# A change to a kernel

A Trainium2 kernel in raw Bass. Each change is traced through the code before it is run; then its result is given, and at the end why.

## The inputs

From the reference program:

~~~python
kernel_name = 'mk_decoder_postln_d2_seqx_r4_fa11b4'
~~~

The reference program's inputs, by name, type and shape:

~~~text
x: float32 [16, 256, 256]
ctx_512: float32 [16, 120, 128]
L0_attn_splat_centers: float32 [16, 16, 16]
L0_attn_splat_deltas: float32 [16, 16, 16]
L0_attn_splat_log_scales: float32 [16, 16]
L0_attn_splat_log_amplitudes: float32 [16, 16]
L0_attn_movement_scale: float32 []
L0_attn_temperature: float32 []
L0_attn_qkv_w: float32 [768, 256]
L0_attn_out_w: float32 [256, 256]
L0_xattn_Wq: float32 [256, 256]
L0_xattn_Wkv: float32 [512, 128]
L0_xattn_Wo: float32 [256, 256]
L0_ffn_router_w: float32 [256, 8]
L0_ffn_router_b: float32 [8]
L0_ffn_expert_w: float32 [8, 256, 256]
L0_ffn_expert_b: float32 [8, 256]
L1_attn_w_qkv: float32 [256, 768]
L1_attn_b_qkv: float32 [768]
L1_attn_w_out: float32 [256, 256]
L1_attn_b_out: float32 [256]
L1_xattn_ln1_g: float32 [256]
L1_xattn_ln1_b: float32 [256]
L1_xattn_ln2_g: float32 [256]
L1_xattn_ln2_b: float32 [256]
L1_xattn_a1_wq: float32 [16, 256, 32]
L1_xattn_a1_wk: float32 [16, 256, 32]
L1_xattn_a1_wv: float32 [16, 256, 32]
L1_xattn_a1_li1_w: float32 [512, 256]
L1_xattn_a1_li1_b: float32 [256]
L1_xattn_a1_lnx_g: float32 [256]
L1_xattn_a1_lnx_b: float32 [256]
L1_xattn_a1_lny_g: float32 [256]
L1_xattn_a1_lny_b: float32 [256]
L1_xattn_a1_ln3_g: float32 [256]
L1_xattn_a1_ln3_b: float32 [256]
L1_xattn_a1_li2_w: float32 [256, 1024]
L1_xattn_a1_li2_b: float32 [1024]
L1_xattn_a1_li3_w: float32 [1024, 256]
L1_xattn_a1_li3_b: float32 [256]
L1_xattn_a2_wq: float32 [16, 256, 32]
L1_xattn_a2_wk: float32 [16, 128, 32]
L1_xattn_a2_wv: float32 [16, 128, 32]
L1_xattn_a2_li1_w: float32 [512, 256]
L1_xattn_a2_li1_b: float32 [256]
L1_xattn_a2_lnx_g: float32 [256]
L1_xattn_a2_lnx_b: float32 [256]
L1_xattn_a2_lny_g: float32 [128]
L1_xattn_a2_lny_b: float32 [128]
L1_xattn_a2_ln3_g: float32 [256]
L1_xattn_a2_ln3_b: float32 [256]
L1_xattn_a2_li2_w: float32 [256, 1024]
L1_xattn_a2_li2_b: float32 [1024]
L1_xattn_a2_li3_w: float32 [1024, 256]
L1_xattn_a2_li3_b: float32 [256]
L1_ffn_expert_sel: float32 [16, 256]
L1_ffn_keys: float32 [16, 256, 64]
L1_ffn_values: float32 [16, 64, 256]
L1_ffn_route_scale: float32 [1]
~~~

## The kernel

This version passes the check below. Parts that the changes do not touch are left out, as marked.

~~~python
from contextlib import ExitStack
import concourse.bass as bass
from concourse import mybir
F32 = mybir.dt.float32
F16 = mybir.dt.float16
BF16 = mybir.dt.bfloat16
ALU = mybir.AluOpType
ACT = mybir.ActivationFunctionType
AX = mybir.AxisListType
P = 128
BATCH, TOK, DM, CTX_TOK, CTX_DIM = 16, 256, 256, 120, 128
LANES = 3
# ... lines 13 to 15 left out
KT = DM // P
EPS = 1e-5
EXPERTS, TOP_EXPERTS, TOP_DIM, TOP_K = 8, 16, 64, 4
HID = 1024
# ... lines 20 to 22 left out
PBUF = 4
PBUF32 = 2
MBUF = 4
W_SCALE = 64.0
P_LOG = 4.1588830833596715
PARTS = ((0, 0), (1, 0), (0, 1))
STAGING = 8
# ... lines 30 to 36 stand in the diff
class Attn:
    def __init__(self, name, dim, keys, scale, causal=False, keep_after=False, splat=False):
        self.name, self.dim, self.keys, self.scale = name, dim, keys, scale
        self.causal, self.keep_after, self.splat = causal, keep_after, splat
        self.tiles = HEADS * dim // P
        self.group = min(HEADS // 2, TOK // (dim + 1))
        self.key_tiles = [(0, min(keys, P))] + ([(P, keys - P)] if keys > P else [])
# ... lines 44 to 53 left out
class Counts:
# ... lines 55 to 65 left out
    def bank_of(self, engine, full):
        return (self.awaited[(str(engine.engine), full.num)] - 1) % RING
# ... lines 68 to 78 left out
LANE = {b: lane for _, b, lane in phase_order()}
PHASES = [(k, b) for k, b, _ in phase_order()]
# ... lines 81 to 92 left out
EARLY = {
# ... lines 94 to 98 left out
    TAIL: (("oT", 9), ("out", 11), ("out2", 12), ("xoT", 16), ("h0", 18), ("h1", 21), ("h2", 25), ("h3", 26), ("xT", 29), ("sel", 31)),
}
LATE = {
    0: (("xT", 2), ("q_raw", 4), ("q", 7), ("k_raw", 10), ("k", 15), ("v", 18)),
    1: (("xT", 2), ("q", 9), ("k", 10), ("v", 13)),
    2: (("xT", 1), ("q", 10), ("k", 13), ("v", 18)),
    3: (("xT", 4), ("q", 9), ("k", 14), ("v", 17)),
# ... lines 106 to 116 left out
    last = PHASE[k, b] - 1 if k < TAIL else first + 1
# ... lines 118 to 153 left out
def decoder(nc, io, out):
    with ExitStack() as ctx:
        def sb(name, shape, dt=F32):
            return ctx.enter_context(nc.sbuf_tensor(name, shape, dt))
        def semaphore(name):
            return ctx.enter_context(nc.semaphore(name))
        def pair(name, tiles, n, partitions=P):
            return sb(name, [partitions, 2, tiles, n], F16)
# ... lines 162 to 166 left out
        w_router = pair("w_router", KT, EXPERTS)
        w_exp = pair("w_exp", EXPERTS * KT, DM)
# ... lines 169 to 175 left out
        w_li2 = [pair(f"w_li2_{a}", KT, HID) for a in range(2)]
        w_li3 = [pair(f"w_li3_{a}", HID // P, DM) for a in range(2)]
        b_li2 = [sb(f"b_li2_{a}", [P, HID // P]) for a in range(2)]
        gx = [sb(f"gx{a}", [P, KT]) for a in range(2)]
        bx = [sb(f"bx{a}", [P, KT]) for a in range(2)]
        gy = [sb("gy0", [P, KT]), sb("gy1", [P, 1])]
        by = [sb("by0", [P, KT]), sb("by1", [P, 1])]
        g3 = [sb(f"g3{a}", [P, KT]) for a in range(2)]
        b3 = [sb(f"b3{a}", [P, KT]) for a in range(2)]
# ... lines 185 to 196 stand in the diff
        ident_h = sb("ident_h", [P, P], F16)
        mask_k = sb("mask_k", [P, P], BF16)
        block16 = sb("block16", [P, 8, 16])
        minus2c = sb("minus2c", [P, KT, P])
        zero_one = sb("zero_one", [P, 33], F16)
        inv_var = sb("inv_var", [P, KT])
# ... lines 203 to 205 left out
        minus_half = sb("minus_half", [P, 2 * NT])
        p_log = sb("p_log", [P, 1])
        pick_row = sb("pick_row", [GROW + 2, 2], F16)
# ... lines 209 to 214 left out
        q_ring, k_ring = (sb(f"{what}_ring", [96, SLOTS, PAIR, TOK], F16) for what in "qk")
        heads16 = {what: nc.dram_tensor(f"{what}_heads16", (2, 5, P, 2 * TOK), F16).ap() for what in "qk"}
        heads32 = {what: nc.dram_tensor(f"{what}_heads32", (2, 3, P, 4 * TOK), F16).ap() for what in "qk"}
# ... lines 218 to 220 left out
        tailT = pair("tailT", KT, TOK)
# ... lines 222 to 224 left out
        p32 = sb("p32", [P, PBUF32, NT * TOK])
        prob = sb("prob", [P, 2, PBUF, NT * TOK], F16)
        hidT = pair("hidT", 4, TOK)
        xT, yT, xoT = inT[:, :, 0:KT, :], inT[:, :, KT:2 * KT, :], oT[:, :, 0:KT, :]
        xs = o_tok[:, :, 0:DM]
        probm = sb("probm", [P, 2, MBUF, NT, P], F16)
        negm = sb("negm", [P, HEADS * NT], F16)
# ... lines 232 to 238 left out
        top8 = sb("top8", [P, NT, 8])
        mr = sb("mr", [P, NT, 24])
        nmax = sb("nmax", [P, NT])
        esum = sb("esum", [P, NT])
        ex = sb("ex", [P, NT, 16])
        gate = sb("gate", [P, NT])
# ... lines 245 to 251 stand in the diff
        ring_a, ring_v, o_bank = bank[0:3], bank[3:6], bank[6:8]
        w_ready = [semaphore("setup_loaded"), semaphore("rows_loaded")]
        w_count = [0] * 2
        staged = [semaphore(f"staged{b}") for b in range(STAGING)]
        high_made = semaphore("high_made")
        low_made = semaphore("low_made")
        s_const = semaphore("s_const")
        a_full, v_full, o_full = semaphore("a_full"), semaphore("v_full"), semaphore("o_full")
# ... lines 260 to 285 left out
        one, sent, upcoming, bank_of = counts.one, counts.sent, counts.upcoming, counts.bank_of
# ... lines 287 to 291 left out
        def spread_row(ap):
            return ap.rearrange("(a n) -> a n", a=1).broadcast_to([P, ap.shape[0]])
# ... lines 294 to 308 left out
        for w, name in ((w_qkv0, "qkv0"), (w_o0, "o0"), (w_q1, "q1"), (w_kv1, "kv1"), (w_o1, "o1"),
                        (w_router, "router")):
            add_weight(w, io[name])
        for n in range(EXPERTS):
            add_weight(w_exp, io["expert_w"][n], n * KT)
        for w, name in ((w_qkv2, "qkv2"), (w_o2, "o2")):
            add_weight(w, io[name])
        for a in range(2):
            for w, name in ((w_aq, f"wq{a}"), (w_ak, f"wk{a}"), (w_av, f"wv{a}"), (w_li1, f"li1_{a}"),
                            (w_li2, f"li2_{a}"), (w_li3, f"li3_{a}")):
                add_weight(w[a], io[name])
        for w, name in ((w_sel, "sel"), (w_keys, "keys"), (w_vals, "values")):
            add_weight(w, io[name])
        with nc.Block() as block:
            @block.sync
            def _(e):
                def stage(n):
                    _, src, tiles, cols = chunks[n]
# ... lines 327 to 329 left out
                needed = [
                    (cen[:, 0], io["centers"].rearrange("(t p) d -> p t d", p=P)),
                    (cen[:, 1], io["centers_t"].rearrange("(t p) d -> p t d", p=P)),
                    (dlt[:, 0], io["deltas"].rearrange("(t p) d -> p t d", p=P)),
                    (dlt[:, 1], io["deltas_t"].rearrange("(t p) d -> p t d", p=P)),
                    (s_small[:, 0:2], io["log_scales"]),
# ... lines 336 to 342 stand in the diff
                    for c, name in enumerate(("ln_g", "ln_b")):
                        needed.append((p32[GROW + a:GROW + a + 1, 0, c * DM:(c + 1) * DM],
                                       io[f"{name}{a}"].rearrange("(a n) -> a n", a=1)))
                needed_later = [(r_router[:, :], spread_row(io["router_b"])), (bq2[:, :], io["bqkv2"]),
                                (r_route[:, :], spread_row(io["route"]))]
                for a in range(2):
                    for dst, src in ((gx, "lnx_g"), (bx, "lnx_b"), (gy, "lny_g"), (by, "lny_b"),
                                     (g3, "ln3_g"), (b3, "ln3_b"), (b_li2, "li2_b")):
                        needed_later.append((dst[a][:, :], io[f"{src}{a}"]))
# ... lines 352 to 362 left out
                for what in "qk":
                    for buffer in range(2):
                        for plane in (3, 4):
                            e.dma_start(heads16[what][buffer, plane].rearrange("(p a) n -> p (a n)", a=4),
                                        hidT[0:32, :, :, :].rearrange("p a t n -> p (a t n)")).then_inc(zeros_stored, 16)
                for b in range(LANES):
                    e.wait_ge(low_made, len(chunks) - STAGING + LANE[b] + 1)
                    e.dma_start(x[LANE[b]][:, :, :], io["x"][b].rearrange("(t p) f -> p t f", p=P)).then_inc(
                        x_in[LANE[b]], 16)
                for b in range(LANES):
                    e.dma_start(cxT[LANE[b]], io["ctx_t"][b]).then_inc(c_in[LANE[b]], 16)
# ... lines 374 to 377 left out
            def _(e):
                g = nc.gpsimd
                made = [0]
                def step(instruction):
                    made[0] += 1
                    instruction.then_inc(s_const, 1)
                    e.wait_ge(s_const, made[0])
# ... lines 385 to 391 stand in the diff
                                         base=0, pattern=[[-1, P]], channel_multiplier=1))
                step(g.affine_select(out=mask_k[:, :], in_=mask_k[:, :], compare_op=ALU.is_ge, fill=NEG,
                                     base=0, pattern=[[1, P]], channel_multiplier=-1))
                step(g.affine_select(out=block16[:, :, :], in_=block16[:, :, :], compare_op=ALU.is_ge, fill=0.0,
# ... lines 396 to 406 stand in the diff
                for part in range(2):
                    for s in range(SETS):
                        step(g.memset(val[s][:, part, :, 32:33], 1.0 - part))
                step(g.memset(lg[:, :, 8:16], LOW))
                step(g.memset(lgv[:, :, :], LOW))
# ... lines 412 to 418 stand in the diff
            def _(e):
                for n, (parts, _, tiles, cols) in enumerate(chunks):
                    if n == STAGING:
                        e.wait_ge(w_ready[0], w_count[0])
                        nc.scalar.activation(s_small[:, 6:10], s_small[:, 0:4], ACT.Exp).then_inc(s_act, 1)
                        nc.scalar.activation(s_small[:, 10:11], s_small[:, 4:5], ACT.Exp, scale=-1.0
                                             ).then_inc(s_act, 1)
                    e.wait_ge(staged[place_of(n)], 16 * (n // STAGING + 1))
                    nc.scalar.activation(parts[:, 0], staging(n, tiles, cols), ACT.Copy, scale=W_SCALE
                                         ).then_inc(high_made, 1)
            @block.vector
            def _(e):
                v = nc.vector
                made = [0]
                def step(instruction):
                    made[0] += 1
                    instruction.then_inc(s_dv, 1)
                    e.wait_ge(s_dv, made[0])
                def constants():
                    e.wait_ge(s_const, n_const)
# ... lines 439 to 442 left out
                    step(v.tensor_tensor(s_small[:, 6:8], s_small[:, 6:8], s_small[:, 6:8], ALU.mult))
                    step(v.tensor_scalar(s_small[:, 6:8], s_small[:, 6:8], 1e-8, None, ALU.add))
                    step(v.reciprocal(s_small[:, 6:8], s_small[:, 6:8]))
                    step(v.tensor_scalar(inv_var[:, :], s_small[:, 6:8], -0.5, None, ALU.mult))
                    step(v.tensor_scalar(s_small[:, 10:11], s_small[:, 10:11], 1.0, None, ALU.add))
                    step(v.reciprocal(s_small[:, 10:11], s_small[:, 10:11]))
                    step(v.tensor_scalar(dlt[:, :, :, :], dlt[:, :, :, :], s_small[:, 10:11], 0.2, ALU.mult, ALU.mult))
                    step(v.tensor_tensor(cen[:, :, :, :], cen[:, :, :, :], dlt[:, :, :, :], ALU.add))
                    step(v.tensor_tensor(dlt[:, 0], cen[:, 0], cen[:, 0], ALU.mult))
                    step(v.tensor_reduce(w_bias[:, :], dlt[:, 0], AX.X, ALU.add))
                    step(v.tensor_tensor(w_bias[:, :], w_bias[:, :], inv_var[:, :], ALU.mult))
                    step(v.tensor_scalar(s_small[:, 5:6], s_small[:, 5:6], 0.1, 10.0, ALU.max, ALU.min))
                    step(v.reciprocal(s_small[:, 5:6], s_small[:, 5:6]))
                    step(v.tensor_scalar(k_scale[:, :], s_small[:, 8:10], s_small[:, 5:6], None, ALU.mult))
                    step(v.tensor_scalar(cen[:, 1], cen[:, 1], -2.0, None, ALU.mult))
                    for t in range(KT):
                        step(v.tensor_tensor(minus2c[:, t].rearrange("p (h s) -> p h s", s=16), block16[:, :, :],
                                             cen[:, 1, t:t + 1, :].broadcast_to([P, 8, 16]), ALU.mult))
                    step(v.tensor_scalar(b_rows[:, 0, :], p32[BROW:BROW + 5, 0, 0:DM], W_SCALE, None, ALU.mult))
                    step(v.scalar_tensor_tensor(b_rows[:, 1, :], p32[BROW:BROW + 5, 0, 0:DM], W_SCALE, b_rows[:, 0, :],
                                                ALU.mult, ALU.subtract))
                    step(v.tensor_scalar(pick_row[GROW:GROW + 2, :], ident_h[GROW:GROW + 2, GROW:GROW + 2], 1 / W_SCALE, None,
                                         ALU.mult))
# ... lines 466 to 473 stand in the diff
                        constants()
                    e.wait_ge(staged[place_of(n)], 16 * (n // STAGING + 1))
                    e.wait_ge(high_made, n + 1)
                    v.scalar_tensor_tensor(parts[:, 1], staging(n, tiles, cols), W_SCALE, parts[:, 0],
                                           ALU.mult, ALU.subtract).then_inc(low_made, 1)
        with nc.Block() as block:
# ... lines 480 to 494 left out
            def _(e):
                mm = nc.tensor.matmul
                releases = {"a": [], "v": []}
                times = {"act": 0, "dve": 0, "split": 0, "v": 0, "features": 0}
                def slot(which, *what, by="act"):
# ... lines 500 to 510 left out
                    return (ring_a if which == "a" else ring_v)[(len(taken) - 1) % RING]
                def to_raw(*what):
                    times["split"] += 1
                    ready[what] = split_done, times["split"]
                    raw_order.append(what)
                def product_of_banks(o, stationary, moving, halves, start):
                    for half, split_half in enumerate(halves):
                        if split_half is not None:
                            e.wait_ge(*was_split(*split_half))
                        for n in (2 * half, 2 * half + 1):
                            for a_, b_ in PARTS:
                                last = mm(o, stationary(a_, n), moving(b_, n), start=start and (n, a_, b_) == (0, 0, 0),
                                          stop=half == 1 and n == 3 and (a_, b_) == PARTS[-1])
                    return last
                def product(o, stationary, moving, n_in, more=False, start=True, low=None, x_moves=True):
                    highs = [(n, a_, b_) for n in range(n_in) for a_, b_ in ((0, 0), (1, 0) if x_moves else (0, 1))]
                    lows = [(n, 0, 1) if x_moves else (n, 1, 0) for n in range(n_in)]
                    for n, a_, b_ in highs:
                        mm(o, stationary(a_, n), moving(b_, n), start=start and (n, a_, b_) == (0, 0, 0), stop=False)
                    if low is not None:
                        e.wait_ge(*was_split(*low))
                    for n, a_, b_ in lows:
                        last = mm(o, stationary(a_, n), moving(b_, n), start=False, stop=n == n_in - 1 and not more)
                    return last
                def stream(ps, times):
                    for _ in range(times):
                        mm(ps[:, :], ident_h[:, :], w_exp[:, 0, 0:2, :].rearrange("p t n -> p (t n)"),
                           start=True, stop=True)
                def transposes(src, n_feat, *what, first=0, by="dve", after=None, meanwhile=0, normed=None):
# ... lines 540 to 553 left out
                    last.then_inc(a_full, one(a_full))
# ... lines 555 to 558 left out
                def feature_major(ws, col, tiles, src, n_in, n_tok, *what, by="act", low=None):
# ... lines 560 to 565 left out
                    for m in range(0, tiles, 2):
                        ps = slot("a", *what, by=by)
                        freed[(*what, m)] = freed[what]
                        for i in range(2):
                            c = col + (m + i) * P
                            last = product(ps[:, i * TOK:i * TOK + n_tok],
                                           lambda wp, n: ws[:, wp, n, c:c + P],
                                           lambda xp, n: src[:, xp, n, 0:n_tok], n_in,
                                           low=low if (m, i) == (0, 0) else None)
                        last.then_inc(a_full, one(a_full))
# ... lines 576 to 621 left out
                def exact_scores(pair):
                    for g in pair:
# ... lines 624 to 626 left out
                        for j, (k0, n) in enumerate(a.key_tiles):
                            i0 = j * P if a.causal else 0
                            mm(ps[0:n, j * TOK:j * TOK + TOK - i0], kk[:, k0:k0 + n], q[:, i0:TOK],
# ... lines 630 to 633 left out
                        if a.causal:
                            blocks = rows[:, :, 0:P]
                            mm(blocks, ident_h[:, :], mask_k[:, :].rearrange("p (a n) -> p a n", a=1
                                                                             ).broadcast_to([P, NT, P]),
                               start=False, stop=False)
                        for i in range(NT):
# ... lines 640 to 644 left out
                            moving = ident_h[:, :]
                            if a.causal and i == 0:
                                pass
                            else:
                                moving = moving.rearrange("p (a n) -> p a n", a=1).broadcast_to([P, times, P])
                            last = mm(o, negm[:, h * NT + i:h * NT + i + 1].broadcast_to([P, n]), moving,
                                      start=False, stop=i == NT - 1)
                        last.then_inc(a_full, one(a_full))
                    freed["ring", pair[0] // PAIR] = a_full, sent(a_full)
                def weighted_values(g):
# ... lines 655 to 665 left out
                    def pr(part, n, c):
                        return prob[0:n, part, g % PBUF, c:c + P]
                    for i in range(NT):
                        c = i * TOK + (h % a.group) * (D + 1)
                        o = o_bank[group % 2][:, c:c + D + 1]
                        if a.keep_after:
                            for part in range(2):
                                mm(o, pr(part, P, i * P), zero_one[:, :], start=part == 0, stop=False)
                            if i == 0:
                                for pp, vp in PARTS:
                                    mm(o, pr(pp, P, TOK), val[s][:, vp, HEADS + h, :], start=False, stop=False)
                            else:
                                for part in range(2):
                                    mm(o, pr(part, P, TOK + P), zero_one[:, :], start=False, stop=False)
                            for pp, vp in PARTS:
                                last = mm(o_bank[group % 2][:, c:c + D], probm[:, pp, g % MBUF, i, :],
# ... lines 682 to 685 left out
                        for j in js:
                            n = a.key_tiles[j][1]
                            c1 = j * TOK + i * P - (j * P if a.causal else 0)
                            for pp, vp in PARTS:
                                last = mm(o, pr(pp, n, c1), val[s][0:n, vp, j * HEADS + h, 32 - D:33],
                                          start=(j, pp, vp) == (0, 0, 0),
                                          stop=j == js[-1] and (pp, vp) == PARTS[-1])
                    if ends_group(a, h):
                        last.then_inc(o_full, one(o_full))
# ... lines 695 to 707 stand in the diff
                    ps = slot("v", "gain")
                    for part in range(2):
# ... lines 710 to 728 stand in the diff
                            yield
                    yield
                    token_major(w2, 0, DM, hidT, 4, token_tiles, "v", k0=4,
                                halves=[(name + "1", k, b, m) for m in (0, 2)])
                    yield
                def between_attentions(k, b):
                    s = LANE[b]
                    if k > 0:
# ... lines 737 to 747 left out
                        token_major(w_out, 0, DM, oT, a.tiles, token_tiles, "v",
                                    bias=(None, None, 0, 1, 2)[k - 1], low=("oT", k, b))
# ... lines 750 to 753 left out
                    if k == 2:
# ... lines 755 to 757 left out
                        token_major(w_router, 0, EXPERTS, xoT, KT, token_tiles, "v", low=("xT_e", k, b))
                        yield
                        gates_transposed(best_ready, k, b)
                        for n in range(EXPERTS):
                            if n in (1, 4):
                                yield
                            if n == 1:
                                e.wait_ge(*moved("gmT", k, b))
# ... lines 766 to 772 stand in the diff
                        yield
                    if k >= 4:
                        i = k - 4
                        to_xT(z[z_of(k, b)], zo_ready, "xoT", k, b, by="act")
                        yield
                        e.wait_ge(*has_high("xoT", k, b))
                        yield from hidden_layer(w_li2[i], w_li3[i], "hidden", k, b, xoT, hidT, bias=3 + i,
                                                low=("xoT", k, b))
                        if k == 4:
                            gain_rows(1)
                            yield
                    if k == 5:
                        to_xT(z[z_of(k, b)], z_ready[s], "xT", k, b)
                        yield
                        e.wait_ge(*has_high("xT", k, b))
                        token_major(w_sel, 0, TOP_EXPERTS, tailT, KT, token_tiles, "a", "sel", k, b, low=("xT", k, b))
                        yield
# ... lines 790 to 796 stand in the diff
                        e.wait_ge(x_in[s], 16 * loads_of(b))
                        to_xT(x[s], None, "xT", k, b)
                    elif k < 3:
                        to_xT(x[s], z_ready[s], "xT", k, b)
                    else:
                        to_xT(z[z_of(k, b)], z_ready[s], "xT", k, b, by="act")
                    if k == 4:
                        e.wait_ge(zc_ready, upcoming(e, zc_ready))
                        ps = slot("a", "yT", k, b)
                        nc.tensor.transpose(ps[:, 0:CTX_TOK], cx[s][0:CTX_TOK, 0:CTX_DIM],
                                            ident[0:CTX_TOK, 0:CTX_TOK]).then_inc(a_full, one(a_full))
                    yield
                    e.wait_ge(*has_high("xT", k, b))
                    w_q, col_q, w_k, col_k, w_v, col_v, y, n_in = (
                        (w_qkv0, 0, w_qkv0, DM, w_qkv0, 2 * DM, xT, KT),
                        (w_q1, 0, w_kv1, 0, w_kv1, DM, yT, 1),
                        (w_qkv2, 0, w_qkv2, DM, w_qkv2, 2 * DM, xT, KT),
                        (w_aq[0], 0, w_ak[0], 0, w_av[0], 0, yT, KT),
                        (w_aq[1], 0, w_ak[1], 0, w_av[1], 0, yT, 1))[k]
                    for what, w, col, source, n, tok in (("q", w_q, col_q, xT, KT, TOK),
                                                         ("k", w_k, col_k, y, n_in, a.keys)):
                        if a.splat:
                            feature_major(w, col, a.tiles, source, n, tok, what + "_raw", k, b,
                                          low=("xT", k, b) if what == "q" else None)
# ... lines 821 to 825 left out
                            for t in range(KT):
                                o = ps[:, t * TOK:(t + 1) * TOK]
                                mm(o, minus2c[:, t], raw[:, r0 + t, :], start=True, stop=False)
                                last = mm(o, block16[:, :, :].rearrange("p a b -> p (a b)"),
                                          raw[:, r0 + KT + t, :], start=False, stop=True)
                            last.then_inc(a_full, one(a_full))
                        else:
                            feature_major(w, col, a.tiles, source, n, tok, what, k, b,
                                          by="act" if a.causal else "dve", low=("xT", k, b) if what == "q" else None)
# ... lines 835 to 838 left out
                for _ in between[FIRST_CHAIN]:
# ... lines 840 to 853 left out
            def _(e):
# ... lines 855 to 862 left out
                def highs(*moves_of):
                    e.wait_ge(a_full, upcoming(e, a_full))
# ... lines 865 to 882 left out
                def next_features(xT, gain=None, offset=None):
# ... lines 884 to 887 left out
                    e.wait_ge(a_full, upcoming(e, a_full))
                    to_features(ring_a[bank_of(e, a_full)], xT, at, scaled(gain, offset)).then_inc(a_done, one(a_done))
                def raw_tiles(tiles, n_tok, high=None, bias=None):
                    at = next_half()
                    for m in range(0, tiles, 2):
                        e.wait_ge(a_full, upcoming(e, a_full))
# ... lines 894 to 896 left out
                        if high is not None:
                            outs.insert(0, high[:, 0, m:m + 2, 0:n_tok])
                        for dst in outs:
                            if bias is None:
                                last = act(dst, src, ACT.Copy, scale=1 / W_SCALE)
                            else:
                                for i in range(2):
                                    last = act(dst[:, i, :], src[:, i, :], ACT.Identity,
                                               bias=bias[:, m + i:m + i + 1], scale=1 / W_SCALE)
                        last.then_inc(a_done, one(a_done))
                def value_tiles(a, s):
                    cols = HEADS * a.dim
                    for group in ([a.key_tiles] if a.dim == 16 else [[t] for t in a.key_tiles]):
                        highs(*((val[s][0:n, 0, k0 // P * HEADS:(k0 // P + 1) * HEADS, 32 - a.dim:32],
                                 lambda ps, i=i, n=n: ps[0:n, i * cols:(i + 1) * cols].rearrange(
                                     "p (h d) -> p h d", d=a.dim), 1 / W_SCALE)
                                for i, (k0, n) in enumerate(group)))
                def exponentials(g):
                    a = ATTNS[ORDER[g][0]]
                    e.wait_ge(a_full, upcoming(e, a_full))
                    ps = ring_a[bank_of(e, a_full)]
# ... lines 918 to 921 left out
                    act(p32[0:n, g % PBUF32, 0:cols], ps[0:n, 0:cols], ACT.Exp, bias=p_log[0:n, :], scale=a.scale)
                    act(prob[0:n, 0, g % PBUF, 0:cols], ps[0:n, 0:cols], ACT.Exp, bias=p_log[0:n, :],
                        scale=a.scale).then_inc(a_done, one(a_done))
                def hidden_layer(k, name, function, bias=None):
                    for part in range(2):
                        at = next_half()
                        for m in range(0, 4, 2):
                            e.wait_ge(a_full, upcoming(e, a_full))
                            ps = ring_a[bank_of(e, a_full)]
                            if bias is None:
                                last = act(raw[:, at + m:at + m + 2, :], ps[:, :].rearrange("p (t n) -> p t n", t=2),
                                           function, scale=1 / W_SCALE)
                            else:
                                for i in range(2):
                                    f = part * 4 + m + i
                                    last = act(raw[:, at + m + i, :], ps[:, i * TOK:(i + 1) * TOK], function,
                                               bias=bias[:, f:f + 1], scale=1 / W_SCALE)
                            last.then_inc(a_done, one(a_done))
                        yield
                    yield
                def between_attentions(k, b):
                    s = PHASE[k, b] % SETS if k < TAIL else None
                    if k > 0:
                        a = ATTNS[k - 1]
                        if a.causal:
                            at = next_half()
                            e.wait_ge(a_full, upcoming(e, a_full))
                            ps = ring_a[bank_of(e, a_full)]
# ... lines 950 to 957 left out
                    if k == 2:
                        next_features(xoT)
                        yield
                        e.wait_ge(nmax_ready, upcoming(e, nmax_ready))
                        for t in range(NT):
                            last = act(ex[:, t, 0:EXPERTS], lg[:, t, 0:EXPERTS], ACT.Exp,
                                       bias=nmax[:, t:t + 1], accum_out=esum[:, t:t + 1])
# ... lines 965 to 971 stand in the diff
                        yield
                    if k >= 4:
                        i = k - 4
                        next_features(xoT, g3[i], b3[i])
                        yield
                        yield from hidden_layer(k, "h", ACT.Gelu, b_li2[i])
                        if k == 4:
                            yield
                    if k == 5:
                        next_features(tailT)
                        yield
                        e.wait_ge(a_full, upcoming(e, a_full))
                        act(ex[:, :, :], ring_a[bank_of(e, a_full)][:, 0:NT * TOP_EXPERTS].rearrange(
                            "p (t n) -> p t n", t=NT), ACT.Exp, scale=-1 / W_SCALE).then_inc(a_done, one(a_done))
                        yield
                        e.wait_ge(a_full, upcoming(e, a_full))
                        act(gmT[:, :, :], ring_a[bank_of(e, a_full)][0:16, :].rearrange("p (c n) -> p c n", c=2),
                            ACT.Copy).then_inc(a_done, one(a_done))
                        yield
                        yield from hidden_layer(k, "r", ACT.Relu)
                        return
                    a = ATTNS[k]
                    if k < 3:
                        next_features(xT)
                    else:
                        i = k - 3
                        at = next_half()
                        e.wait_ge(a_full, upcoming(e, a_full))
                        ps = ring_a[bank_of(e, a_full)]
                        if i == 0:
                            last = to_features(ps, inT, at, scaled(gx[i], bx[i]), scaled(gy[i], by[i]))
                        else:
                            last = to_features(ps, xT, at, scaled(gx[i], bx[i]))
                        last.then_inc(a_done, one(a_done))
                        if i == 1:
                            e.wait_ge(a_full, upcoming(e, a_full))
                            ps = ring_a[bank_of(e, a_full)]
                            for dst in (yT[:, 0, 0, 0:CTX_TOK], raw[:, at + 2, 0:CTX_TOK]):
                                last = act(dst, ps[:, 0:CTX_TOK], ACT.Identity, bias=by[i][:, 0:1],
# ... lines 1011 to 1013 left out
                    if a.splat:
                        for part in range(2):
# ... lines 1016 to 1018 left out
                            e.wait_ge(a_full, upcoming(e, a_full))
                            ps = ring_a[bank_of(e, a_full)]
                            for t in range(KT):
                                last = act(raw[:, at + t, :], ps[:, t * TOK:(t + 1) * TOK], ACT.Exp,
                                           bias=w_bias[:, t:t + 1], scale=inv_var[:, t:t + 1])
                            last.then_inc(a_done, one(a_done))
                            yield
                    else:
                        for what, n, bias in (("q", TOK, bq2[:, 0:2]), ("k", a.keys, bq2[:, 2:4])):
                            if stored_ahead(k, b, what) > 0:
                                e.wait_ge(stored, stored_ahead(k, b, what))
                            if a.causal:
                                raw_tiles(a.tiles, n, made[what], bias)
                            else:
                                for m in range(0, a.tiles, 2):
                                    highs((made[what][:, 0, m:m + 2, 0:n], lambda ps: two(ps)[:, :, 0:n], 1 / W_SCALE))
# ... lines 1035 to 1038 left out
                for _ in between[FIRST_CHAIN]:
# ... lines 1040 to 1049 left out
            def _(e):
# ... lines 1051 to 1055 left out
                def norm_begin(src, n=P, nt=NT, twice=False):
# ... lines 1057 to 1065 left out
                    if twice:
                        v.tensor_scalar(veps[i][0:n, nt:2 * nt], mv[i][0:n, 0:nt, 1], 1.0 + EPS, EPS * EPS,
                                        ALU.mult, ALU.add).then_inc(dve_step, one(dve_step))
# ... lines 1069 to 1071 left out
                def norm_end(number, src, dst, ready=dve_step, n=P, nt=NT):
                    i = (number - 1) % 2
                    e.wait_ge(rstd_ready, number)
                    for t in range(nt):
                        v.tensor_scalar(dst[0:n, t, :], src[0:n, t, :], mv[i][0:n, t, 0:1], rstd[i][0:n, t:t + 1],
                                        ALU.subtract, ALU.mult).then_inc(ready, one(ready))
                    e.wait_ge(ready, sent(ready))
                def norm_end_with_gain(number, src, dst, c=0):
# ... lines 1080 to 1084 left out
                    for t in range(NT):
                        v.scalar_tensor_tensor(dst[:, t, :], src[:, t, :], mv[i][:, t, 0:1], rows[:, 0:DM],
                                               ALU.subtract, ALU.mult).then_inc(dve_step, one(dve_step))
                    for t in range(NT):
                        e.wait_ge(dve_step, begun + 1 + t)
                        signal = dve_step if t < NT - 1 else v_done
                        v.scalar_tensor_tensor(dst[:, t, :], dst[:, t, :], rstd[i][:, c + t:c + t + 1], rows[:, DM:2 * DM],
                                               ALU.mult, ALU.add).then_inc(signal, one(signal))
# ... lines 1093 to 1096 left out
                def split(src, high, low, scale=None):
                    if scale is None:
                        v.tensor_copy(high, src).then_inc(dve_step, one(dve_step))
                        e.wait_ge(dve_step, sent(dve_step))
                        return v.tensor_tensor(low, src, high, ALU.subtract)
                    v.tensor_scalar(high, src, scale, None, ALU.mult).then_inc(dve_step, one(dve_step))
                    e.wait_ge(dve_step, sent(dve_step))
                    return v.scalar_tensor_tensor(low, src, scale, high, ALU.mult, ALU.subtract)
# ... lines 1105 to 1112 left out
                def next_bank():
                    e.wait_ge(high_ready, upcoming(e, high_ready))
                    return ring_a[low_banks[(counts.awaited[(str(e.engine), high_ready.num)]) - 1]]
                def split_xT(xT, *what):
                    lows(xT[:, 1], xT[:, 0])
                def split_heads(a, what, k, b):
                    n = a.keys if what == "k" else TOK
                    high, low = (made[what][:, part, 0:a.tiles, 0:n] for part in range(2))
# ... lines 1121 to 1186 left out
                def add_bank(dst, other, scale=1 / W_SCALE):
                    e.wait_ge(v_full, upcoming(e, v_full))
                    ps = ring_v[bank_of(e, v_full)][:, :].rearrange("p (t n) -> p t n", t=NT)
                    v.scalar_tensor_tensor(dst[:, :, :], ps, scale, other[:, :, :],
                                           ALU.mult, ALU.add).then_inc(v_done, one(v_done))
                    e.wait_ge(v_done, sent(v_done))
                def hidden_layer(name, k, b, hidT, dst, gated=False):
                    for part in range(2):
                        if part == 1:
                            add_bank(dst, dst)
                        at = 4 * (moves[0] % 2)
                        moves[0] += 1
                        for m in (0, 2):
                            e.wait_ge(*moved(name + str(part), k, b, m))
                            tiles = raw[:, at + m:at + m + 2, :]
                            if gated:
                                r = tiles.rearrange("p t n -> p (t n)")
                                e.wait_ge(v_full, upcoming(e, v_full))
                                v.tensor_tensor(r, ring_v[bank_of(e, v_full)][:, :], r, ALU.mult
                                                ).then_inc(v_done, one(v_done))
                                e.wait_ge(v_done, sent(v_done))
                            split(tiles, hidT[:, 0, m:m + 2, :], hidT[:, 1, m:m + 2, :]
                                  ).then_inc(split_done, one(split_done))
                        yield
                    add_bank(dst, dst)
                def choose_best():
                    e.wait_ge(v_full, upcoming(e, v_full))
                    v.scalar_tensor_tensor(
# ... lines 1215 to 1217 left out
                        ALU.mult, ALU.add).then_inc(v_done, one(v_done))
                    e.wait_ge(v_done, sent(v_done))
                    for t in range(NT):
                        v.max(top8[:, t], lg[:, t, 0:EXPERTS]).then_inc(dve_step, one(dve_step))
                    e.wait_ge(dve_step, sent(dve_step))
                    v.tensor_copy(lgv[:, :, 0:1], top8[:, :, 0:1]).then_inc(dve_step, one(dve_step))
                    v.tensor_scalar(nmax[:, :], top8[:, :, 0], -1.0, None, ALU.mult).then_inc(nmax_ready, one(nmax_ready))
# ... lines 1225 to 1228 left out
                    v.tensor_scalar(gm[:, :, 0:EXPERTS], mr[:, :, 0:EXPERTS], MARK, None, ALU.is_equal).then_inc(dve_step, one(dve_step))
# ... lines 1230 to 1232 left out
                    for t in range(NT):
                        v.tensor_scalar(gm[:, t, 0:EXPERTS], gm[:, t, 0:EXPERTS], gate[:, t:t + 1],
                                        None, ALU.mult).then_inc(dve_step, one(dve_step))
                    e.wait_ge(dve_step, sent(dve_step))
                    split(gm[:, :, :], gm_parts[:, 0], gm_parts[:, 1]).then_inc(best_ready, one(best_ready))
# ... lines 1238 to 1240 left out
                def choose_four(k, b):
# ... lines 1242 to 1258 left out
                    v.tensor_scalar(gate[:, :], gate[:, :], r_route[:, 0:1], None, ALU.mult).then_inc(dve_step, one(dve_step))
                    v.scalar_tensor_tensor(gm[:, :, :], mr[:, :, 0:16], 2.0, pe16[:, :, 0:16],
                                           ALU.is_equal, ALU.mult).then_inc(dve_step, one(dve_step))
# ... lines 1262 to 1266 left out
                    split(gm[:, :, :], gm_parts[:, 0], gm_parts[:, 1]).then_inc(four_ready, one(four_ready))
# ... lines 1268 to 1271 left out
                def between_attentions(k, b):
# ... lines 1273 to 1307 left out
                    if k == 2:
# ... lines 1309 to 1312 left out
                        for n in range(EXPERTS):
# ... lines 1314 to 1319 left out
                            for t in range(NT):
                                signal = dve_step if t < NT - 1 else v_done
                                v.scalar_tensor_tensor(x[s][:, t, :], ps[:, t * DM:(t + 1) * DM],
                                                       gmw[:, t, n:n + 1], x[s][:, t, :],
                                                       ALU.mult, ALU.add).then_inc(signal, one(signal))
# ... lines 1325 to 1383 left out
                    else:
                        at = next_half("yT", k, b)
                        low_part(xT[:, 1], raw[:, at:at + KT, :], xT[:, 0]).then_inc(dve_step, one(dve_step))
# ... lines 1387 to 1389 left out
                    for what in ("q", "k"):
                        if a.splat:
                            at = next_half(what + "_raw", k, b)
                            v.tensor_tensor(raw[:, at + KT:at + 2 * KT, :], raw[:, at:at + 2, :],
                                            raw[:, at:at + 2, :], ALU.mult).then_inc(split_done, one(split_done))
# ... lines 1395 to 1418 left out
            def _(e):
                g = nc.gpsimd
                def root(n=P, nt=NT, twice=False):
# ... lines 1422 to 1424 left out
                    g.tensor_tensor(rstd[i][0:n, 0:cols], veps[i][0:n, 0:cols],
                                    minus_half[0:n, 0:cols], ALU.pow).then_inc(rstd_ready, one(rstd_ready))
# ... lines 1427 to 1433 left out
                def masked_exponentials(n):
                    e.wait_ge(*low_made_of(n))
                    for part in range(2):
                        for t in range(NT):
                            c = t * TOK + t * P
                            last = g.affine_select(out=probm[:, part, n % MBUF, t, :],
                                                   in_=prob[:, part, n % PBUF, c:c + P],
                                                   compare_op=ALU.is_gt, fill=0.0, base=0,
                                                   pattern=[[-1, P]], channel_multiplier=1)
# ... lines 1443 to 1493 left out
            def _(e):
# ... lines 1495 to 1506 left out
                def fetch_ctx(b):
                    e.wait_ge(*was_split("xT", 1, b))
# ... lines 1509 to 1525 left out
                def fill(m):
# ... lines 1527 to 1616 left out
def kernel(**inputs):
# ... lines 1618 to 1623 left out
    io = {name: nc.dram_tensor(f"in_{name}", a.shape, _mybir.dt.from_np(a.dtype), kind="ExternalInput").ap()
# ... lines 1625 to 1629 left out
~~~

## The check

Each version is built for the chip and then run in the instruction-level simulator with its race detector on. The run must end, and the outputs must be finite and agree with the reference within bounds. A version can fail by a data race, a semaphore race, a deadlock, NaN or inf, wrong values, a read of memory that it has not written, or a refusal by the build. The simulator fills memory that was never written with NaN and refuses most reads of bytes that still belong to an earlier tile. The race detector takes semaphore waits and drains, with what follows from them, as order. Queue order serves between TensorE's matmuls and transposes, except in the row-tile case below; on another engine it does not order a compute instruction's write after an earlier compute instruction's read, whatever the distance. It also counts as data races, when nothing orders them, two engines on one PSUM bank and 32-partition quadrant, reads included; two matmuls from different row tiles of one tiling mode into one bank and quadrant; and two Pool instructions in which different Q7 cores both read or both write the same 16 partitions, the cores being counted from each operand's start partition. A wait on an engine's compute instruction covers its earlier compute instructions. Most reads of SBUF or PSUM bytes last written under another tensor's name are refused, padding included.

## Change 1, to the kernel above

~~~diff
--- before.py
+++ after.py
@@ -30,7 +30,7 @@
 SLOTS = 4
 PLANES = {"q": (0, 1, 0), "k": (0, 0, 1)}
 PAIR = 2
-BROW, GROW, EROW = 32, 64, 96
+BROW, GROW = 32, 64
 STREAM_NORM, STREAM_GATES, STREAM_HEADS, STREAM_ROWS = 0, 0, 0, 2
 EXACT_LAG = 2
 PV_LAG = 4
@@ -185,12 +185,11 @@
         w_sel = pair("w_sel", KT, TOP_EXPERTS)
         w_keys = pair("w_keys", KT, HID)
         w_vals = pair("w_vals", HID // P, DM)
-        small = sb("spread_and_rows", [EROW + 16, HID // P, P], F16)
-        spread = small[0:TOP_EXPERTS]
+        small = sb("gates_and_rows", [GROW + 2, 8, P], F16)
+        gmT = small[0:16, 0:4].rearrange("p (a c) n -> p a (c n)", a=2)
+        b_exp = small[0:EXPERTS, 4:8].rearrange("p (a c) n -> p a (c n)", a=2)
         b_rows = small[BROW:BROW + 5, 0:4].rearrange("p (a c) n -> p a (c n)", a=2)
         g_rows = small[GROW:GROW + 2, :].rearrange("p (a c) n -> p a (c n)", a=2)
-        b_exp = small[EROW:EROW + EXPERTS, 0:4].rearrange("p (a c) n -> p a (c n)", a=2)
-        gates_e = small[EROW:EROW + 16, 4:8].rearrange("p (a c) n -> p a (c n)", a=2)
         r_router = sb("r_router", [P, EXPERTS])
         r_route = sb("r_route", [P, 1])
         ident = sb("ident", [P, P])
@@ -245,7 +244,6 @@
         gm = sb("gm", [P, NT, 16])
         gmw = sb("gmw", [P, NT, EXPERTS])
         gm_parts = sb("gm_parts", [P, 2, NT, 16], F16)
-        gmT = sb("gmT", [16, 2, TOK], F16)
         pe16 = sb("pe16", [P, NT, 24])
         pv = sb("pv", [P, NT, 8])
         bank = [ctx.enter_context(nc.psum_tensor(f"bank{i}", [P, 512], F32)) for i in range(8)]
@@ -336,7 +334,7 @@
                     (s_small[:, 2:4], io["log_amps"]),
                     (s_small[:, 4:5], spread_row(io["movement"])),
                     (s_small[:, 5:6], spread_row(io["temperature"])),
-                    (p32[EROW:EROW + EXPERTS, 1, 0:DM], io["expert_b"])]
+                    (p32[0:EXPERTS, 1, 0:DM], io["expert_b"])]
                 for r, name in enumerate(("bo2", "li1_b0", "li1_b1", "li3_b0", "li3_b1")):
                     needed.append((p32[BROW + r:BROW + r + 1, 0, 0:DM], io[name].rearrange("(a n) -> a n", a=1)))
                 for a in range(2):
@@ -385,7 +383,7 @@
                 g.memset(hidT[0:32, :, :, :], 0.0).then_inc(zeros_made, 1)
                 for t in (ident, ident_h, mask_k):
                     step(g.memset(t[:], 0.0))
-                for t in (block16[:], spread, minus_half[:], zero_one[:]):
+                for t in (block16[:], minus_half[:], zero_one[:]):
                     step(g.memset(t, 1.0))
                 for t in (ident, ident_h):
                     step(g.affine_select(out=t[:, :], in_=t[:, :], compare_op=ALU.not_equal, fill=1.0,
@@ -396,11 +394,6 @@
                                      base=0, pattern=[[-16, 8], [0, 16]], channel_multiplier=1))
                 step(g.affine_select(out=block16[:, :, :], in_=block16[:, :, :], compare_op=ALU.is_ge, fill=0.0,
                                      base=15, pattern=[[16, 8], [0, 16]], channel_multiplier=-1))
-                step(g.affine_select(out=spread[:, :, :], in_=spread[:, :, :], compare_op=ALU.is_ge, fill=0.0,
-                                     base=0, pattern=[[P, HID // P], [1, P]], channel_multiplier=-TOP_DIM))
-                step(g.affine_select(out=spread[:, :, :], in_=spread[:, :, :], compare_op=ALU.is_ge, fill=0.0,
-                                     base=TOP_DIM - 1, pattern=[[-P, HID // P], [-1, P]],
-                                     channel_multiplier=TOP_DIM))
                 step(g.memset(zero_one[:, 0:32], 0.0))
                 step(g.memset(minus_half[:, :], -0.5))
                 step(g.memset(p_log[:, :], P_LOG))
@@ -412,7 +405,7 @@
                 step(g.memset(pe16[:, :, 16:24], -1.0))
                 step(g.memset(pv[:, :, :], -1.0))
                 step(g.memset(gm[:, :, :], 0.0))
-            n_const = len("ident ident_h mask_k".split()) + 4 + 2 + 5
+            n_const = len("ident ident_h mask_k".split()) + 3 + 2 + 3
             s_act = semaphore("s_act")
             s_dv = semaphore("s_dv")
             @block.scalar
@@ -466,8 +459,8 @@
                     step(v.tensor_scalar(g_rows[:, 0, :], p32[GROW:GROW + 2, 0, :], W_SCALE, None, ALU.mult))
                     step(v.scalar_tensor_tensor(g_rows[:, 1, :], p32[GROW:GROW + 2, 0, :], W_SCALE, g_rows[:, 0, :],
                                                 ALU.mult, ALU.subtract))
-                    step(v.tensor_scalar(b_exp[:, 0, :], p32[EROW:EROW + EXPERTS, 1, 0:DM], W_SCALE, None, ALU.mult))
-                    step(v.scalar_tensor_tensor(b_exp[:, 1, :], p32[EROW:EROW + EXPERTS, 1, 0:DM], W_SCALE, b_exp[:, 0, :],
+                    step(v.tensor_scalar(b_exp[:, 0, :], p32[0:EXPERTS, 1, 0:DM], W_SCALE, None, ALU.mult))
+                    step(v.scalar_tensor_tensor(b_exp[:, 1, :], p32[0:EXPERTS, 1, 0:DM], W_SCALE, b_exp[:, 0, :],
                                                 ALU.mult, ALU.subtract))
                 for n, (parts, _, tiles, cols) in enumerate(chunks):
                     if n == STAGING:
@@ -695,13 +688,12 @@
                         freed["group", k, b] = group + 1
                 def gates_transposed(chosen, k, b):
                     ps = slot("a", "gmT", k, b)
-                    row = EROW if k == 2 else 0
                     stream(ps, STREAM_GATES)
                     e.wait_ge(chosen, upcoming(e, chosen))
                     for part in range(2):
                         for t in range(NT):
                             c = part * TOK + t * P
-                            last = mm(ps[row:row + 16, c:c + P], gm_parts[:, part, t, :], ident_h[:, :],
+                            last = mm(ps[0:16, c:c + P], gm_parts[:, part, t, :], ident_h[:, :],
                                       start=True, stop=True)
                     last.then_inc(a_full, one(a_full))
                 def gain_rows(i):
@@ -710,19 +702,22 @@
                         last = mm(ps[:, :], pick_row[GROW:GROW + 2, i:i + 1].broadcast_to([2, P]),
                                   g_rows[:, part, :], start=part == 0, stop=part == 1)
                     last.then_inc(v_full, one(v_full))
-                def hidden_layer(w1, w2, name, k, b, xT, hidT, bias=None, gates=None, low=None):
+                def hidden_layer(w1, w2, name, k, b, xT, hidT, bias=None, gated=False, low=None):
                     for part in range(2):
                         feature_major(w1, part * 4 * P, 4, xT, KT, TOK, name + str(part), k, b,
                                       low=low if part == 0 else None)
                         if part == 1:
                             token_major(w2, 0, DM, hidT, 4, token_tiles, "v", bias=bias,
                                         halves=[(name + "0", k, b, m) for m in (0, 2)])
-                        if gates is not None:
+                        if gated:
                             for m in range(part * 4, part * 4 + 4, 2):
                                 ps = slot("v", "mix")
                                 for i in range(2):
+                                    column = P // TOP_DIM * (m + i)
+                                    gate_of = ident_h[0:TOP_EXPERTS, column:column + P // TOP_DIM].rearrange(
+                                        "p (c a) -> p c a", a=1).broadcast_to([TOP_EXPERTS, P // TOP_DIM, TOP_DIM])
                                     for p_ in range(2):
-                                        last = mm(ps[:, i * TOK:(i + 1) * TOK], gates[:, m + i, :], gmT[:, p_, :],
+                                        last = mm(ps[:, i * TOK:(i + 1) * TOK], gate_of, gmT[:, p_, :],
                                                   start=p_ == 0, stop=p_ == 1)
                                 last.then_inc(v_full, one(v_full))
                         if part == 0:
@@ -766,7 +761,7 @@
                                 ps = slot("v")
                                 for t in range(NT):
                                     last = product(ps[:, t * DM:(t + 1) * DM],
-                                                   lambda gp, _: gates_e[0:EXPERTS, gp, t * P:t * P + P],
+                                                   lambda gp, _: gmT[0:EXPERTS, gp, t * P:t * P + P],
                                                    lambda bp, _: b_exp[:, bp, :], 1)
                                 last.then_inc(v_full, one(v_full))
                             token_major(w_exp, 0, DM, xoT, KT, token_tiles, "v", k0=n * KT)
@@ -790,7 +785,7 @@
                         gates_transposed(four_ready, k, b)
                         yield
                         e.wait_ge(*moved("gmT", k, b))
-                        yield from hidden_layer(w_keys, w_vals, "relu", k, b, tailT, hidT, gates=spread)
+                        yield from hidden_layer(w_keys, w_vals, "relu", k, b, tailT, hidT, gated=True)
                         return
                     a = ATTNS[k]
                     if k == 0:
@@ -965,7 +960,7 @@
                         last.then_inc(exps_ready, one(exps_ready))
                         yield
                         e.wait_ge(a_full, upcoming(e, a_full))
-                        act(gates_e[:, :, :], ring_a[bank_of(e, a_full)][EROW:EROW + 16, :].rearrange("p (c n) -> p c n", c=2),
+                        act(gmT[:, :, :], ring_a[bank_of(e, a_full)][0:16, :].rearrange("p (c n) -> p c n", c=2),
                             ACT.Copy).then_inc(a_done, one(a_done))
                         yield
                         yield
~~~

### Trace

1. The hunks in order.
 - EROW is removed.
 - `small` becomes [66, 8, 128] F16 and holds `gmT` (rows 0-15, blocks 0-3), `b_exp` (rows 0-7, blocks 4-7), `b_rows` and `g_rows`. `spread` and `gates_e` go.
 - The separate `gmT` tensor is removed.
 - The DMA of `expert_b` lands in `p32[0:8, 1, 0:256]`.
 - The Pool memset of `spread` and its two `affine_select` steps go, and `n_const` changes.
 - DVE builds `b_exp` from the new p32 rows.
 - `gates_transposed` always writes PSUM rows 0-15.
 - `hidden_layer` takes `gated` and builds its stationary operand from `ident_h`.
 - The expert bias product reads `gmT[0:8]`.
 - The tail call passes `gated=True`.
 - ACT at k == 2 writes `gmT` from PSUM rows 0-15.

2. Do the views in `small` overlap?
 - `gmT` is `small[0:16, 0:4]` with a=2 and c=2, giving [16, 2, 256]; TOK is 256. `b_exp` is `small[0:8, 4:8]`, giving [8, 2, 256]; DM is 256.
 - On rows 0-7, `gmT` takes bytes 0-1023 and `b_exp` bytes 1024-2047.
 - `b_rows` covers rows 32-36 and `g_rows` rows 64-65, the last that 66 partitions allow. HID//P was 8, so the free size is unchanged.
 - All four views are disjoint and in bounds. Dropping a separate tensor can only lower the space used.

3. Does `n_const` still name the right Pool step?
 - Old count: 3 memsets + 4 memsets + 2 identity selects + 1 for mask_k + 2 for block16 + 2 for spread = 14, against 3+4+2+5 = 14.
 - New count: 3 + 3 + 2 + 1 + 2 = 11, against 3+3+2+3 = 11.
 - DVE's `e.wait_ge(s_const, n_const)` thus passes just after block16's second select. Each step waits for its own increment, so value 11 has one meaning.
 - `constants()` reads `ident_h` and `block16`, both finished by then. The later memsets of zero_one and minus_half lay beyond the count before as well, and no printed line of `constants()` reads them.

4. Who writes `p32[0:8, 1, 0:256]`, and what else could touch it?
 - The DMA stays in the `needed` list. The other printed p32 destinations are slot 0, rows 32-36 and 64-65.
 - DVE reads `p32[0:EXPERTS, 1, 0:DM]` and writes `b_exp[:, 0, :]`. The next step then reads both p32 and `b_exp[:, 0, :]`, behind the wait inside `step`.
 - Both SBUF inputs start at partition 0, so they share a quadrant. The Trainium skill's VectorE page ties the hang to inputs starting in different quadrants, and that form is absent.
 - The wait for the DMA is in left-out lines, but the same list entry carries it. ACT's `exponentials` overwrites p32 only in the second Block.

5. Did the removed Pool steps protect anything? They filled `small[0:16]` with ones and a band. The new `gmT` bytes are never filled in setup. Their first write must be ACT's copy at k == 2, `act(gmT[:, :, :], ...[0:16, :])`, over all 16 rows and both parts. The PE reader is preceded by `e.wait_ge(*moved("gmT", k, b))` at n == 1. The bias product follows that wait in the printed order, although six lines begin inside a partly elided region. No unwritten read shows.

6. PSUM in `gates_transposed`.
 - Stationary `gm_parts[:, part, t, :]` is [128, 16] and moving `ident_h` is [128, 128], so the output is 16 rows by 128 columns at c = 0, 128, 256, 384. All 512 columns of rows 0-15 are filled.
 - Each matmul has start=True and stop=True, so clearing the bank's bits loses no sum.
 - ACT waits on `a_full` from the last matmul, and the slot is taken through `slot("a", "gmT", k, b)` as before. Moving from quadrant 3 to quadrant 0 stays inside one ring bank, which slot() hands over whole.
 - The k == 5 path already used rows 0-15.

7. Expert bias product: stationary `gmT[0:8, gp, t*128:+128]` and moving `b_exp[:, bp, :]`, both from partition 0, K = 8, output [128, 256]. Row positions agree. The PARTS-style pairs (0,0), (1,0), (0,1) are formed as before. gm holds gate values in columns 0-7 in k == 2, so the rows match the experts.

8. Is the new stationary operand the same matrix?
 - Old spread[e, t, p] was 1 where 0 <= 128t + p - 64e <= 63, hence e = 2t + p//64.
 - New: `column = P // TOP_DIM * (m + i)` = 2(m+i), and `ident_h[0:16, column:column + 2]` becomes [16, 2, 1], then [16, 2, 64]. Column j of 128 selects e = 2(m+i) + j//64.
 - First trip m=0, i=0: experts 0 and 1. Middle, m=2, i=1: 6 and 7. Last, m=6, i=1: 14 and 15, columns 14:16 of `ident_h`. Identical in each case.
 - `ident_h` is 1.0 on the diagonal, so the values agree exactly.

9. Is that operand legal? Its partitions come from dim 0 with a one-row step; later dims are (1, 2) and (0, 64), along the partition. The Trainium skill's SBUF page asks exactly that of dim 0. Zero-step stationary operands are already used in `negm[...].broadcast_to([P, n])` and `pick_row[...]`. A three-dimensional stationary operand is not among the printed uses; moving ones are. Whether the builder objects to the extra dim is not stated by the skill. Two free dims fit the step/count pairs an operand carries. A small doubt stays.

10. One buffer now serves k == 2 and k == 5. Can ACT overwrite it while PE still reads?
 - Each ACT copy waits for `a_full` of its own `gates_transposed`. A wait on a PE instruction covers earlier PE instructions, so every gmT read issued before that point is ordered.
 - The danger is a later read by the other user: the tail's `hidden_layer` reads gmT across several yields (parts 0 and 1), and k == 2 reads it at n == 1 after yields. That needs two `between_attentions` generators interleaved, one at k = 2 and one in the tail's gated layer.
 - `last = PHASE[k, b] - 1 if k < TAIL else first + 1` shows a chain spanning phases, so overlap of neighbouring chains is conceivable. The tail's gates come after "sel" at 31, near its end; k == 2's gates come early in its chain.
 - A clash would need attention (1, b') placed right behind (4, b). The phase order and the chain driver are left out. No printed line shows a clash.

11. ACT's write on its own side: successive gmT copies are both on ACT, with an `a_full` wait between them whose PE producer follows reads that waited for `moved("gmT", ...)`. Write after write is therefore chained through PE.

12. Weighing: layout, counts, values, quadrants and waits all close. The riskiest new access is ACT's k == 2 write of the shared `gmT`, closed for earlier readers by `e.wait_ge(a_full, upcoming(e, a_full))`. What remains is the unseen chain interleaving, then the three-dimensional stationary operand. The forecast is a pass.

Verdict before the run: it passes the check (chance of passing: 79 in 100).

### Result

The version was refused by the build.

~~~text
AssertionError: matmul: the stationary operand (lhsT) lowers to [[128, 16], [1, 2], [0, 64]], which must be a [K, M] pattern with exactly one free dimension (got 3 dims including the partition dim); slice or rearrange lhsT so its free dims merge (the compiler back end: "RHS AP can only have one free dimension")
  line 839, in _: turn("tensor", between, n, 0)
  line 136, in turn: next(between[chain])
  line 788, in between_attentions: yield from hidden_layer(w_keys, w_vals, "relu", k, b, tailT, hidT, gated=True)
  line 720, in hidden_layer: last = mm(ps[:, i * TOK:(i + 1) * TOK], gate_of, gmT[:, p_, :],
~~~

## Trying a fix

The build refuses `gate_of`, the stationary operand that change 1 gives the tail's gated `hidden_layer`. In its pattern `[[128, 16], [1, 2], [0, 64]]`, `[128, 16]` is 16 rows of `ident_h`, `[1, 2]` is the two columns from `column`, and `[0, 64]` is each column repeated `TOP_DIM` times. Steps 1 and 0 cannot merge, so two free dimensions remain, or 3 with the partition dimension, where one is allowed. The old `spread[:, m + i, :]` had one. Step 9 named this doubt but did not settle it. A repair that keeps `ident_h` must give one free dimension per matmul. One column broadcast to 64 does, as `negm` and `pick_row` already do for stationary operands. Two such matmuls fill output partitions 0-63 and 64-127. No other printed stationary operand has the slip.

~~~diff
--- before.py
+++ after.py
@@ -714,10 +714,11 @@
                                 ps = slot("v", "mix")
                                 for i in range(2):
-                                    column = P // TOP_DIM * (m + i)
-                                    gate_of = ident_h[0:TOP_EXPERTS, column:column + P // TOP_DIM].rearrange(
-                                        "p (c a) -> p c a", a=1).broadcast_to([TOP_EXPERTS, P // TOP_DIM, TOP_DIM])
-                                    for p_ in range(2):
-                                        last = mm(ps[:, i * TOK:(i + 1) * TOK], gate_of, gmT[:, p_, :],
-                                                  start=p_ == 0, stop=p_ == 1)
+                                    for c in range(P // TOP_DIM):
+                                        column = P // TOP_DIM * (m + i) + c
+                                        gate_of = ident_h[0:TOP_EXPERTS, column:column + 1].broadcast_to(
+                                            [TOP_EXPERTS, TOP_DIM])
+                                        for p_ in range(2):
+                                            last = mm(ps[c * TOP_DIM:(c + 1) * TOP_DIM, i * TOK:(i + 1) * TOK],
+                                                      gate_of, gmT[:, p_, :], start=p_ == 0, stop=p_ == 1)
                                 last.then_inc(v_full, one(v_full))
                         if part == 0:
~~~

Each stationary operand becomes one column repeated 64 times, one free dimension. Column 2(m + i) + c fills partitions 64c to 64c + 63, the same matrix as before. Each two-part sum closes before the next start, and the halves lie in different quadrants but one row tile. The semaphore count is unchanged, because only the last matmul signals. New is a 64-column output at partition 64; the shared `gmT` is untested beyond the build and is the larger risk. A pass is likely. Chance of passing: 84 in 100.

The patched version passed the check.

The run confirms that single-column stationary operands with half-height outputs pass the build, the simulator and the race detector, with the shared `gmT` in place; the patched version was not run on a chip. The patch cures the fault for the check and keeps every part of the change. It adds no waits. It gives up the single full-height product, issuing eight matmuls per "mix" bank instead of four.

## Why change 1 failed

The deciding rule comes from the build's message: a matmul's stationary operand is a `[K, M]` pattern with one free dimension, so its later dims must merge. Before the change, `gates[:, m + i, :]` over `spread` protected these lines: it was 128 contiguous columns. The two-expert band lay in stored data rather than in the access pattern.

On a chip. The build refuses this version, so no program exists and nothing reaches a chip.

The trace in hindsight. Step 9 went wrong. It reached the right operand and noted that "A three-dimensional stationary operand is not among the printed uses; moving ones are", then let it through with "Two free dims fit the step/count pairs an operand carries". That carried the general room for dims in an operand's encoding over to the stationary side of a matmul, unchecked.

The printed code pointed the other way. `negm[...].broadcast_to([P, n])` and `pick_row[...].broadcast_to([2, P])` each repeat a single column, `minus2c[:, t]` is contiguous, and `block16[:, :, :].rearrange("p a b -> p (a b)")` is flattened explicitly. Among the printed matmul operands, broadcasts with an extra dim, such as `ident_h` to `[P, times, P]`, stand only in the moving place. That pattern was a reason to ask whether the new dims merge, and to give the doubt more weight. Step 12 ranked it behind the interleaving of chains, and the patched version passed with the shared `gmT` unchanged.

Step 8's expert arithmetic and step 3's counts, 14 before and 11 after, recount correctly.

To carry over. When a change builds a matmul's stationary operand by broadcasting or rearranging, write out its lowered step and count pairs and check that the free dims merge into one; a form used as the moving operand is no evidence for the stationary one.
